# A change to a kernel

A Trainium2 kernel in raw Bass. Each change is traced through the code before it is run; then its result is given, and at the end why.

## The inputs

From the reference program:

~~~python
kernel_name = 'mk_xattn_ffn_d1_seqx_r8_38d9ca'
~~~

The reference program's inputs, by name, type and shape:

~~~text
x: float32 [8, 256, 256]
ctx_2048: float32 [8, 1601, 256]
L0_xattn_W_fc: float32 [256, 256]
L0_xattn_b_fc: float32 [256]
L0_xattn_W_q: float32 [256, 256]
L0_xattn_b_q: float32 [256]
L0_xattn_W_k: float32 [256, 256]
L0_xattn_b_k: float32 [256]
L0_xattn_W_v: float32 [256, 256, 1, 1]
L0_xattn_b_v: float32 [256]
L0_ffn_gate_w: float32 [256, 8]
L0_ffn_base_gate_up: float32 [256, 1024]
L0_ffn_base_down: float32 [512, 256]
L0_ffn_expert_gate_up: float32 [8, 256, 1024]
L0_ffn_expert_down: float32 [8, 512, 256]
~~~

## The kernel

This version passes the check below.

~~~python
from contextlib import ExitStack
import concourse.bass as bass
from concourse import mybir
F32 = mybir.dt.float32
F32R = mybir.dt.float32r
ALU = mybir.AluOpType
ACT = mybir.ActivationFunctionType
AX = mybir.AxisListType
P = 128
B = 8
NQ = 256
NK = 1601
D = 256
KC = D // P
H = 16
DH = D // H
PAIRS = H // 2
EPS = 1e-5
QT = NQ // P
KT = -(-NK // P)
VS = DH + 1
VW = H * VS + 32 - VS
CHUNKS = [(0, NQ)] + [(o, 256) for o in range(0, NK - 65, 256)] + [(NK - 66, 66)]
NCH = len(CHUNKS)
RANGES = [(0, 402), (402, 400), (802, 400), (NK - 400, 400)]
HQ = H * QT
GROUPS = 4
STEPS = GROUPS * KT
def side_order():
    chunk = [("turn", 0), ("fc", 0), ("resid", 0), ("fc", 1), ("proj", 0)]
    for c in range(2, NCH):
        chunk += [("fc", c), ("proj", c - 1), ("val", c - 1)]
    chunk += [("proj", NCH - 1), ("val", NCH - 1)]
    score = [("score", n) for n in range(len(RANGES) * HQ)]
    need = [next(c for c in range(1, NCH) if min(CHUNKS[c][0] + CHUNKS[c][1], NK) >= o + w) for o, w in RANGES]
    steps = [[] for _ in range(STEPS)]
    done, nc_, ns_ = {}, 0, 0
    for s in range(STEPS - 3):
        while nc_ < len(chunk) and nc_ <= s * 0.9:
            steps[s].append(chunk[nc_])
            done[chunk[nc_]] = s
            nc_ += 1
        left = STEPS - 4 - s
        quota = -(-(len(score) - ns_) // max(left, 1)) if s >= 10 else 0
        quota = min(quota, 4)
        for _ in range(quota):
            if ns_ < len(score) and s >= done.get(("proj", need[ns_ // HQ]), STEPS) + 3:
                steps[s].append(score[ns_])
                ns_ += 1
    assert nc_ == len(chunk) and ns_ == len(score), (nc_, ns_)
    steps[STEPS - 2].append(("turnmax", 0))
    return steps
SIDE = side_order()
UNITS = [u for step in SIDE for u in step]
NU = len(UNITS)
UNIT_AT = {u: n for n, u in enumerate(UNITS)}
assert NU % 2 == 0
FIRST_UNIT = [sum(len(x) for x in SIDE[:s]) for s in range(STEPS + 1)]
STACK_DMAS = {c: 24 if c == 0 else 12 for c in range(NCH)}
STACK_SUM = [16 * sum(STACK_DMAS[i] for i in range(c)) for c in range(NCH + 1)]
def key_tile(kt):
    k0 = kt * P
    c = min(1 + k0 // 256, NCH - 1)
    return c, k0 - CHUNKS[c][0], min(P, NK - k0)
def setup(nc, t, x, weights, w_q, b_v):
    with ExitStack() as tmp:
        wraw = tmp.enter_context(nc.sbuf_tensor("wraw", [P, 3, KC, D], F32))
        xall = tmp.enter_context(nc.sbuf_tensor("xall", [P, B * QT, D], F32))
        stats = tmp.enter_context(nc.sbuf_tensor("stats", [P, B * QT, 6], F32))
        mv = tmp.enter_context(nc.sbuf_tensor("mv", [P, B * QT, 2], F32))
        half = tmp.enter_context(nc.sbuf_tensor("half", [P, B * QT], F32))
        vare = tmp.enter_context(nc.sbuf_tensor("vare", [P, B * QT], F32))
        w_in = [tmp.enter_context(nc.semaphore(f"w_in{i}")) for i in range(3)]
        x_all_in = tmp.enter_context(nc.semaphore("x_all_in"))
        small_in = tmp.enter_context(nc.semaphore("small_in"))
        w_hi_done = tmp.enter_context(nc.semaphore("w_hi_done"))
        w_lo_done = tmp.enter_context(nc.semaphore("w_lo_done"))
        stats_done = tmp.enter_context(nc.semaphore("stats_done"))
        var_done = tmp.enter_context(nc.semaphore("var_done"))
        rstd_done = tmp.enter_context(nc.semaphore("rstd_done"))
        set_done = tmp.enter_context(nc.semaphore("set_done"))
        ones_done = tmp.enter_context(nc.semaphore("ones_done"))
        with nc.Block() as block:
            @block.sync
            def _(sp):
                sp.dma_start(xall[:, :, :], x.rearrange("b (t p) d -> p (b t) d", p=P)).then_inc(x_all_in, 16)
                for i, w in enumerate(weights):
                    sp.dma_start(wraw[:, i, :, :], w.rearrange("(c p) n -> p c n", p=P)).then_inc(w_in[i], 16)
                for i, bias in enumerate(t.bias_in):
                    sp.dma_start(t.bias[:, i, :], bias.rearrange("(c p) -> p c", p=P),
                                 allow_slow_non_contiguous=True).then_inc(small_in, 16)
                sp.dma_start(t.bv[:, :], b_v.partition_broadcast(P)).then_inc(small_in, 16)
                sp.dma_start(t.wq[:, :, :], w_q.rearrange("(c p) n -> p c n", p=P)).then_inc(small_in, 16)
                sp.wait_ge(small_in, 16 * (len(t.bias_in) + 2))
            @block.gpsimd
            def _(pool):
                pool.memset(t.ident[:, :], 0.0).then_inc(set_done, 1)
                pool.memset(half[:, :], -0.5).then_inc(set_done, 1)
                pool.wait_ge(set_done, 1)
                pool.affine_select(out=t.ident[:, :], in_=t.ident[:, :], compare_op=ALU.not_equal, fill=1.0,
                                   base=0, pattern=[[-1, P]], channel_multiplier=1).then_inc(set_done, 1)
                for par in range(2):
                    pool.wait_ge(set_done, 3 + 3 * par)
                    pool.memset(t.qst[par][:, :, :].bitcast(F32), 0.0).then_inc(set_done, 1)
                    pool.wait_ge(set_done, 4 + 3 * par)
                    pool.memset(t.kst[par][96:97, :, :].bitcast(F32), 1.0).then_inc(set_done, 1)
                    pool.wait_ge(set_done, 5 + 3 * par)
                    pool.memset(t.v[par][:, :, :], 1.0).then_inc(set_done, 1)
                pool.wait_ge(var_done, 1)
                pool.wait_ge(set_done, 2)
                pool.tensor_tensor(t.rstd[:, :], vare[:, :], half[:, :], ALU.pow).then_inc(rstd_done, 1)
                pool.wait_ge(rstd_done, 1)
                pool.wait_ge(set_done, 9)
            @block.vector
            def _(dve):
                dve.wait_ge(x_all_in, 16)
                for i in range(B * QT):
                    dve.bn_stats(stats[:, i, :], xall[:, i, :]).then_inc(stats_done, 1)
                dve.wait_ge(stats_done, B * QT)
                for i in range(B * QT):
                    dve.bn_aggr(mv[:, i, :], stats[:, i, :]).then_inc(stats_done, 1)
                dve.wait_ge(stats_done, 2 * B * QT)
                dve.tensor_scalar(vare[:, :], mv[:, :, 1], EPS, None, ALU.add).then_inc(var_done, 1)
                dve.tensor_copy(t.mean[:, :], mv[:, :, 0]).then_inc(var_done, 1)
                for i in range(3):
                    dve.wait_ge(w_hi_done, i + 1)
                    dve.tensor_tensor(t.wlo[:, i, :, :], wraw[:, i, :, :], t.whi[:, i, :, :].bitcast(F32),
                                      ALU.subtract).then_inc(w_lo_done, 1)
                dve.wait_ge(w_lo_done, 3)
                dve.wait_ge(var_done, 2)
            @block.scalar
            def _(act):
                for i in range(3):
                    act.wait_ge(w_in[i], 16)
                    act.activation(t.whi[:, i, :, :], wraw[:, i, :, :], ACT.Copy).then_inc(w_hi_done, 1)
def attention(nc, t, x, ctx_t, x1):
    with ExitStack() as ctx:
        def sb(name, shape, dt):
            return ctx.enter_context(nc.sbuf_tensor(name, shape, dt))
        def sem(name):
            return ctx.enter_context(nc.semaphore(name))
        raw = sb("raw", [P, KC, 256], F32)
        chi = sb("chi", [P, KC, 256], F32R)
        clo = sb("clo", [P, KC, 256], F32R)
        fc = sb("fc", [P, KC, 256], F32)
        fhi = sb("fhi", [P, KC, 256], F32R)
        flo = sb("flo", [P, KC, 256], F32R)
        phi = sb("phi", [P, KC, 256], F32R)
        plo = sb("plo", [P, KC, 256], F32R)
        xn = fc
        res = [sb(f"res{i}", [P, QT, D], F32) for i in range(2)]
        prob = [sb(f"prob{i}", [P, 4 * NQ], F32) for i in range(2)]
        accsb = sb("accsb", [P, NQ], F32)
        att = accsb[:, 0:P].rearrange("p (q j d) -> p q j d", q=QT, d=DH)
        rec = sb("rec", [P, QT, 4], F32)
        mx = sb("mx", [P, HQ, len(RANGES)], F32)
        mxr = sb("mxr", [P, HQ], F32)
        mrow = sb("mrow", [HQ, P], F32R)
        st = [ctx.enter_context(nc.psum_tensor(f"st{i}", [P, 4 * NQ], F32)) for i in range(2)]
        acc = [ctx.enter_context(nc.psum_tensor(f"acc{i}", [P, 512], F32)) for i in range(2)]
        side = [ctx.enter_context(nc.psum_tensor(f"side{i}", [P, 512], F32)) for i in range(2)]
        side_full = sem("side_full")
        side_free = [sem("side_free0"), sem("side_free1")]
        raw_in = sem("raw_in")
        x_in = sem("x_in")
        xn_done = sem("xn_done")
        xb_done = sem("xb_done")
        hi_c = sem("hi_c")
        lo_c = sem("lo_c")
        hi_f = sem("hi_f")
        lo_f = sem("lo_f")
        phi_done = sem("phi_done")
        stack_in = sem("stack_in")
        row_in = sem("row_in")
        mx_done = sem("mx_done")
        st_full = sem("st_full")
        exp_done = sem("exp_done")
        pv_done = sem("pv_done")
        acc_out = sem("acc_out")
        ot_full = sem("ot_full")
        rec_done = sem("rec_done")
        norm_done = sem("norm_done")
        x1_ready = sem("x1_ready")
        x1_out = sem("x1_out")
        def after(eng, s, value, first):
            if not first:
                eng.wait_ge(s, value)
        def unit_full(eng, b, n):
            eng.wait_ge(side_full, b * NU + n + 1)
        def unit_out(eng, b, n):
            eng.wait_ge(side_free[n % 2], b * (NU // 2) + n // 2 + 1)
        def pe_unit(pe, b, par, n, first):
            kind, c = UNITS[n]
            bank = side[n % 2]
            after(pe, side_free[n % 2], b * (NU // 2) + n // 2, first and n < 2)
            if kind == "turn":
                pe.wait_ge(xn_done, QT * b + QT)
                for k in range(KC):
                    for q in range(QT):
                        mm = pe.transpose(bank[:, (k * QT + q) * P:(k * QT + q + 1) * P],
                                          xn[:, q, k * P:(k + 1) * P], t.ident[:, :])
            elif kind == "resid":
                unit_out(pe, b, UNIT_AT["fc", 0])
                for q in range(QT):
                    for k in range(KC):
                        mm = pe.transpose(bank[:, q * D + k * P:q * D + (k + 1) * P],
                                          fc[:, k, q * P:(q + 1) * P], t.ident[:, :])
            elif kind == "proj" and c == 0:
                for m in range(KC):
                    for k in range(KC):
                        mm = pe.matmul(bank[:, m * 256:m * 256 + NQ], t.wq[:, k, m * P:(m + 1) * P], fc[:, k, :],
                                       start=(k == 0), stop=(k == KC - 1))
            elif kind in ("fc", "proj"):
                w = CHUNKS[c][1]
                if kind == "fc":
                    pe.wait_ge(lo_c, NCH * b + c + 1)
                    wi, hi, lo = 0, chi, clo
                else:
                    pe.wait_ge(lo_f, (NCH - 1) * b + c)
                    wi, hi, lo = 1, fhi, flo
                for m in range(KC):
                    i = 0
                    for k in range(KC):
                        for wt, mov in ((t.whi, hi), (t.whi, lo), (t.wlo, hi)):
                            mm = pe.matmul(bank[:, m * 256:m * 256 + w], wt[:, wi, k, m * P:(m + 1) * P],
                                           mov[:, k, 0:w], start=(i == 0), stop=(i == 3 * KC - 1))
                            i += 1
            elif kind == "val":
                pe.wait_ge(lo_f, (NCH - 1) * b + c)
                tiles = [kt for kt in range(KT) if key_tile(kt)[0] == c]
                for j, kt in enumerate(tiles):
                    _, o, rows = key_tile(kt)
                    i = 0
                    for k in range(KC):
                        for a, wt in ((fhi, t.whi), (fhi, t.wlo), (flo, t.whi)):
                            mm = pe.matmul(bank[0:rows, j * D:(j + 1) * D], a[:, k, o:o + rows],
                                           wt[:, 2, k, :], start=(i == 0), stop=(i == 3 * KC - 1))
                            i += 1
            elif kind == "score":
                r, hq = divmod(c, HQ)
                if hq == 0:
                    o, w = RANGES[r]
                    last = next(i for i in range(1, NCH) if min(CHUNKS[i][0] + CHUNKS[i][1], NK) >= o + w)
                    pe.wait_ge(stack_in, b * STACK_SUM[NCH] + STACK_SUM[last + 1])
                o, w = RANGES[r]
                mm = pe.matmul(bank[:, 0:w], t.qst[par][0:96, hq // 4, (hq % 4) * P:(hq % 4 + 1) * P],
                               t.kst[par][0:96, hq // 4, o:o + w], start=True, stop=True)
            else:
                pe.wait_ge(mx_done, b + 1)
                mm = pe.transpose(bank[0:HQ, 0:P], mxr[:, :], t.ident[:, :])
            mm.then_inc(side_full, 1)
        def act_chunk_high(act, c):
            w = CHUNKS[c][1]
            act.activation(chi[:, :, 0:w], raw[:, :, 0:w], ACT.Copy).then_inc(hi_c, 1)
        def act_fc_high(act, b, c):
            w = CHUNKS[c][1]
            unit_out(act, b, UNIT_AT["fc", c])
            act.activation(fhi[:, :, 0:w], fc[:, :, 0:w], ACT.Copy).then_inc(hi_f, 1)
        def act_unit(act, b, par, n, first):
            kind, c = UNITS[n]
            bank = side[n % 2]
            if kind in ("resid", "score"):
                return
            unit_full(act, b, n)
            if kind == "turn":
                after(act, lo_c, NCH * b, first)
                act.activation(raw[:, :, :], bank[:, :].rearrange("p (k q) -> p k q", k=KC),
                               ACT.Copy).then_inc(side_free[n % 2], 1)
                unit_out(act, b, n)
                act_chunk_high(act, 0)
            elif kind == "fc":
                w = CHUNKS[c][1]
                if c == 1:
                    unit_full(act, b, UNIT_AT["proj", 0])
                else:
                    after(act, lo_f, (NCH - 1) * b + max(c - 1, 0), first and c == 0)
                for m in range(KC):
                    op = act.activation(fc[:, m, 0:w], bank[:, m * 256:m * 256 + w], ACT.Relu,
                                        bias=t.bias[:, 0, m:m + 1])
                op.then_inc(side_free[n % 2], 1)
                if c + 1 < NCH:
                    act.wait_ge(raw_in, 16 * ((NCH - 1) * b + c + 1))
                    act_chunk_high(act, c + 1)
                if c == 1:
                    act_fc_high(act, b, 1)
            elif kind == "proj":
                w = CHUNKS[c][1]
                after(act, stack_in, b * STACK_SUM[NCH] + STACK_SUM[c], first and c == 0)
                for m in range(KC):
                    op = act.activation(phi[:, m, 0:w], bank[:, m * 256:m * 256 + w], ACT.Identity,
                                        bias=t.bias[:, 1 if c == 0 else 2, m:m + 1])
                op.then_inc(phi_done, 1)
            elif kind == "val":
                tiles = [kt for kt in range(KT) if key_tile(kt)[0] == c]
                rows = key_tile(tiles[0])[2]
                k = len(tiles)
                dst = t.v[par][0:rows, tiles[0]:tiles[0] + k, 0:H * VS].rearrange("p k (h s) -> p k h s", s=VS)
                act.activation(dst[:, :, :, 0:DH],
                               bank[0:rows, 0:k * D].rearrange("p (k h s) -> p k h s", k=k, s=DH),
                               ACT.Copy).then_inc(side_free[n % 2], 1)
                if c + 1 < NCH:
                    act_fc_high(act, b, c + 1)
            else:
                after(act, row_in, 16 * b, first)
                act.activation(mrow[:, :], bank[0:HQ, 0:P], ACT.Copy, scale=-1.0).then_inc(side_free[n % 2], 1)
        def dve_unit(dve, b, par, n):
            kind, c = UNITS[n]
            bank = side[n % 2]
            if kind == "resid":
                unit_full(dve, b, n)
                dve.wait_ge(xb_done, b + 1)
                dve.tensor_tensor(res[par][:, :, :], bank[:, :].rearrange("p (q d) -> p q d", q=QT),
                                  res[par][:, :, :], ALU.add).then_inc(side_free[n % 2], 1)
            elif kind == "proj":
                w = CHUNKS[c][1]
                dve.wait_ge(phi_done, NCH * b + c + 1)
                for m in range(KC):
                    op = dve.scalar_tensor_tensor(plo[:, m, 0:w], in0=bank[:, m * 256:m * 256 + w],
                                                  scalar=t.bias[:, 1 if c == 0 else 2, m:m + 1],
                                                  in1=phi[:, m, 0:w].bitcast(F32), op0=ALU.add, op1=ALU.subtract)
                op.then_inc(side_free[n % 2], 1)
            elif kind == "score":
                r, hq = divmod(c, HQ)
                unit_full(dve, b, n)
                dve.tensor_reduce(mx[:, hq, r:r + 1], bank[:, 0:RANGES[r][1]], AX.X, ALU.max)\
                   .then_inc(side_free[n % 2], 1)
                if c == len(RANGES) * HQ - 1:
                    unit_out(dve, b, n)
                    unit_out(dve, b, n - 1)
                    dve.tensor_reduce(mxr[:, :], mx[:, :, :], AX.X, ALU.max).then_inc(mx_done, 1)
        def dve_normalise_input(dve, b, par):
            dve.wait_ge(x_in, 16 * (b + 1))
            for q in range(QT):
                mean, rstd = t.mean[:, bass.ds(QT * b + q, 1)], t.rstd[:, bass.ds(QT * b + q, 1)]
                dve.tensor_scalar(xn[:, q, :], res[par][:, q, :], mean, rstd, ALU.subtract, ALU.mult).then_inc(xn_done, 1)
        def pool_side(pool, b, par, first):
            def low_chunk(c):
                w = CHUNKS[c][1]
                pool.wait_ge(hi_c, NCH * b + c + 1)
                pool.tensor_tensor(clo[:, :, 0:w], raw[:, :, 0:w], chi[:, :, 0:w].bitcast(F32),
                                   ALU.subtract).then_inc(lo_c, 1)
            def low_fc(c):
                w = CHUNKS[c][1]
                pool.wait_ge(hi_f, (NCH - 1) * b + c)
                pool.tensor_tensor(flo[:, :, 0:w], fc[:, :, 0:w], fhi[:, :, 0:w].bitcast(F32),
                                   ALU.subtract).then_inc(lo_f, 1)
            pool.wait_ge(xn_done, QT * (b + 1))
            for q in range(QT):
                op = pool.tensor_tensor(res[par][:, q, :], res[par][:, q, :], t.bv[:, :], ALU.add)
            op.then_inc(xb_done, 1)
            low_chunk(0)
            for c in range(NCH):
                if c + 1 < NCH:
                    low_chunk(c + 1)
                if c > 0:
                    low_fc(c)
        def sp_load_x(sp, b, par, first):
            after(sp, x1_out, 16 * (b - 1), first)
            sp.dma_start(res[par][:, :, :], x[b].rearrange("(t p) d -> p t d", p=P)).then_inc(x_in, 16)
        def sp_side(sp, b, par):
            for c in range(1, NCH):
                o, w = CHUNKS[c]
                sp.wait_ge(lo_c, NCH * b + c)
                sp.dma_start(raw[:, :, 0:w], ctx_t[b].rearrange("(k p) n -> p k n", p=P)[:, :, o:o + w])\
                  .then_inc(raw_in, 16)
                if c >= 2:
                    sp_stack(sp, b, par, c - 2)
            sp_stack(sp, b, par, NCH - 2)
            sp_stack(sp, b, par, NCH - 1)
            unit_out(sp, b, UNIT_AT["turnmax", 0])
            sp.dma_start(t.qst[par][96:97, :, :].rearrange("p a n -> p (a n)").bitcast(F32),
                         mrow[:, :].bitcast(F32)).then_inc(row_in, 16)
        def sp_stack(sp, b, par, c):
            unit_out(sp, b, UNIT_AT["proj", c])
            for g in range(3):
                for p in range(4):
                    if c == 0:
                        part = (phi, phi, plo)[g]
                        for j in range(2):
                            dst = t.qst[par][32 * g + 16 * j:32 * g + 16 * j + 16, p::4, j * NQ:(j + 1) * NQ]
                            src = part[32 * p + 16 * j:32 * p + 16 * j + 16, :, 0:NQ]
                            sp.dma_start(dst.bitcast(F32), src.bitcast(F32)).then_inc(stack_in, 16)
                    else:
                        o, w = CHUNKS[c]
                        lead = max(CHUNKS[c - 1][0] + CHUNKS[c - 1][1] - o, 0) if c > 1 else 0
                        part = (phi, plo, phi)[g]
                        dst = t.kst[par][32 * g:32 * g + 32, p::4, o + lead:o + w]
                        src = part[32 * p:32 * p + 32, :, lead:w]
                        sp.dma_start(dst.bitcast(F32), src.bitcast(F32)).then_inc(stack_in, 16)
        def pe_scores(pe, b, par, s, first):
            g, kt = divmod(s, KT)
            rows = key_tile(kt)[2]
            if s == 0:
                pe.wait_ge(row_in, 16 * (b + 1))
            after(pe, exp_done, STEPS * b + s - 1, first and s < 2)
            for i in range(2):
                mm = pe.matmul(st[s % 2][0:rows, i * 2 * NQ:(i + 1) * 2 * NQ],
                               t.kst[par][0:97, 2 * g + i, kt * P:kt * P + rows],
                               t.qst[par][0:97, 2 * g + i, :], start=True, stop=True)
            mm.then_inc(st_full, 1)
        def pe_values(pe, b, par, s, first):
            g, kt = divmod(s, KT)
            rows = key_tile(kt)[2]
            pe.wait_ge(exp_done, STEPS * b + s + 1)
            if kt == 0:
                after(pe, norm_done, GROUPS * b + g - 1, first and g < 2)
            for j in range(4):
                h = 4 * g + j
                mm = pe.matmul(acc[g % 2][32 * j:32 * j + 32, 0:NQ], t.v[par][0:rows, kt, VS * h:VS * h + 32],
                               prob[s % 2][0:rows, j * NQ:(j + 1) * NQ], start=(kt == 0), stop=(kt == KT - 1))
            mm.then_inc(pv_done, 1)
        def pe_turn_out(pe, b, g):
            pe.wait_ge(acc_out, GROUPS * b + g + 1)
            for q in range(QT):
                mm = pe.transpose(acc[g % 2][:, NQ + q * P:NQ + (q + 1) * P], accsb[:, q * P:(q + 1) * P],
                                  t.ident[:, :])
            mm.then_inc(ot_full, 1)
        def dve_acc_out(dve, b, g, first):
            dve.wait_ge(pv_done, STEPS * b + KT * (g + 1))
            after(dve, ot_full, GROUPS * b + g, first and g == 0)
            after(dve, x1_ready, GROUPS * b + g, first and g == 0)
            dve.tensor_copy(accsb[:, :], acc[g % 2][:, 0:NQ]).then_inc(acc_out, 1)
        def dve_normalise(dve, b, par, g):
            dve.wait_ge(ot_full, GROUPS * b + g + 1)
            o = acc[g % 2][:, NQ:2 * NQ].rearrange("p (q j s) -> p q j s", q=QT, s=32)
            dve.reciprocal(rec[:, :, :], o[:, :, :, DH]).then_inc(rec_done, 1)
            dve.wait_ge(rec_done, GROUPS * b + g + 1)
            dve.tensor_tensor(att, o[:, :, :, 0:DH],
                              rec[:, :, :].unsqueeze(3).broadcast_to([P, QT, 4, DH]),
                              ALU.mult).then_inc(norm_done, 1)
            dve.wait_ge(norm_done, GROUPS * b + g + 1)
            r = res[par][:, :, g * 4 * DH:(g + 1) * 4 * DH]
            dve.tensor_tensor(r, r, att.rearrange("p q j s -> p q (j s)"), ALU.add)\
               .then_inc(x1_ready, 1)
        def sp_store(sp, b, par):
            sp.wait_ge(x1_ready, GROUPS * (b + 1))
            sp.dma_start(x1[b].rearrange("(t p) d -> p t d", p=P), res[par][:, :, :]).then_inc(x1_out, 16)
        def batches(eng, body):
            body(0, 0, True, False)
            with eng.Fori(0, B // 2 - 1) as i:
                body(2 * i + 1, 1, False, False)
                body(2 * i + 2, 0, False, False)
            body(B - 1, 1, False, True)
        with nc.Block() as block:
            @block.sync
            def _(sp):
                def body(b, par, first, last):
                    if not last:
                        sp_load_x(sp, b + 1, 1 - par, first)
                        sp_side(sp, b + 1, 1 - par)
                    sp_store(sp, b, par)
                sp_load_x(sp, 0, 0, True)
                sp_side(sp, 0, 0)
                batches(sp, body)
                sp.wait_ge(x1_out, 16 * B)
            @block.gpsimd
            def _(pool):
                pool_side(pool, 0, 0, True)
                with pool.Fori(0, B // 2 - 1) as i:
                    pool_side(pool, 2 * i + 1, 1, False)
                    pool_side(pool, 2 * i + 2, 0, False)
                pool_side(pool, B - 1, 1, False)
            @block.scalar
            def _(act):
                def body(b, par, first, last):
                    for s in range(STEPS):
                        rows = key_tile(s % KT)[2]
                        act.wait_ge(st_full, STEPS * b + s + 1)
                        if not (first and s < 2):
                            act.wait_ge(pv_done, STEPS * b + s - 1)
                        act.activation(prob[s % 2][0:rows, :], st[s % 2][0:rows, :], ACT.Exp,
                                       scale=float(DH) ** -0.5).then_inc(exp_done, 1)
                        if not last:
                            for n in range(FIRST_UNIT[s], FIRST_UNIT[s + 1]):
                                act_unit(act, b + 1, 1 - par, n, False)
                for n in range(NU):
                    act_unit(act, 0, 0, n, True)
                batches(act, body)
            @block.vector
            def _(dve):
                def body(b, par, first, last):
                    if not last:
                        dve_normalise_input(dve, b + 1, 1 - par)
                    for s in range(STEPS):
                        g, kt = divmod(s, KT)
                        if kt == 1 and g > 0:
                            dve_acc_out(dve, b, g - 1, first)
                        if kt == 3 and g > 0:
                            dve_normalise(dve, b, par, g - 1)
                        if not last:
                            for n in range(FIRST_UNIT[s], FIRST_UNIT[s + 1]):
                                dve_unit(dve, b + 1, 1 - par, n)
                    dve_acc_out(dve, b, GROUPS - 1, first)
                    dve_normalise(dve, b, par, GROUPS - 1)
                dve_normalise_input(dve, 0, 0)
                for n in range(NU):
                    dve_unit(dve, 0, 0, n)
                batches(dve, body)
            @block.tensor
            def _(pe):
                def body(b, par, first, last):
                    for s in range(STEPS):
                        g, kt = divmod(s, KT)
                        pe_scores(pe, b, par, s, first)
                        lo, hi = FIRST_UNIT[s], FIRST_UNIT[s + 1]
                        mid = (lo + hi) // 2
                        if not last:
                            for n in range(lo, mid):
                                pe_unit(pe, b + 1, 1 - par, n, False)
                        if s > 0:
                            pe_values(pe, b, par, s - 1, first)
                        if kt == 2 and g > 0:
                            pe_turn_out(pe, b, g - 1)
                        if not last:
                            for n in range(mid, hi):
                                pe_unit(pe, b + 1, 1 - par, n, False)
                    pe_values(pe, b, par, STEPS - 1, first)
                    pe_turn_out(pe, b, GROUPS - 1)
                for n in range(NU):
                    pe_unit(pe, 0, 0, n, True)
                batches(pe, body)
I = 512
E = 8
FT = I // P
T = B * NQ // P
TW = 512
TC = B * NQ // TW
def ffn(nc, ident, x1, gate_w, gate_up, down, out):
    with ExitStack() as ctx:
        def sb(name, shape, dt):
            return ctx.enter_context(nc.sbuf_tensor(name, shape, dt))
        def sem(name):
            return ctx.enter_context(nc.semaphore(name))
        y = sb("y", [P, T, D], F32)
        stats = sb("stats2", [P, T, 6], F32)
        mv = sb("mv2", [P, T, 2], F32)
        vare = sb("vare2", [P, T], F32)
        half = sb("half2", [P, T], F32)
        rstd = sb("rstd2", [P, T], F32)
        xn = sb("xn2", [P, 2, D], F32)
        xnt = sb("xnt", [P, KC, T * P], F32)
        gw = sb("gw", [P, KC, E], F32)
        lt = sb("lt", [E, T * P], F32)
        top = sb("top", [P, T], F32)
        ex = sb("ex", [P, T, E], F32)
        pr = sb("pr", [P, T, E], F32)
        beats = sb("beats", [P, T, E, E], F32)
        rank = sb("rank", [P, T, E], F32)
        comb = sb("comb", [P, T, E + 1], F32)
        wgu = [sb(f"wgu{i}", [P, KC, 2 * I], F32) for i in range(2)]
        wdn = [sb(f"wdn{i}", [P, FT, D], F32) for i in range(2)]
        sil = [sb(f"sil{i}", [P, TW], F32) for i in range(2)]
        h = [sb(f"h{i}", [P, FT, TW], F32) for i in range(2)]
        pg = [ctx.enter_context(nc.psum_tensor(f"pg{i}", [P, TW], F32)) for i in range(2)]
        pu = [ctx.enter_context(nc.psum_tensor(f"pu{i}", [P, TW], F32)) for i in range(2)]
        py = [ctx.enter_context(nc.psum_tensor(f"py{i}", [P, D], F32)) for i in range(4)]
        y_in = sem("y_in")
        gw_in = sem("gw_in")
        w_in = [sem("ew_in0"), sem("ew_in1")]
        out_done = sem("out_done")
        st_done = sem("st_done")
        v_done = sem("v_done")
        half_done = sem("half_done")
        r_done = sem("r_done")
        n_done = sem("n_done")
        turned = sem("turned")
        xnt_done = sem("xnt_done")
        logit_full = sem("logit_full")
        lt_done = sem("lt_done")
        lt_turned = sem("lt_turned")
        chain = sem("chain")
        sub_done = sem("sub_done")
        exp_done = sem("gate_exp_done")
        comb_done = sem("comb_done")
        g_full = sem("g_full")
        sil_done = sem("sil_done")
        h_done = sem("h_done")
        y_full = sem("y_full")
        y_done = sem("y_done")
        def after(eng, s, value, first):
            if not first:
                eng.wait_ge(s, value)
        def experts(eng, body):
            body(0, 0, True)
            body(1, 1, False)
            with eng.Fori(1, E // 2) as i:
                body(2 * i, 0, False)
                body(2 * i + 1, 1, False)
            body(E, 0, False)
        with nc.Block() as block:
            @block.sync
            def _(sp):
                sp.dma_start(y[:, :, :], x1.rearrange("b (t p) d -> p (b t) d", p=P)).then_inc(y_in, 16)
                sp.dma_start(gw[:, :, :], gate_w.rearrange("(k p) e -> p k e", p=P)).then_inc(gw_in, 16)
                def load(e, par, first):
                    after(sp, y_full, T * (e - 1), first)
                    sp.dma_start(wgu[par][:, :, :], gate_up[e].rearrange("(k p) n -> p k n", p=P))\
                      .then_inc(w_in[par], 16)
                    sp.dma_start(wdn[par][:, :, :], down[e].rearrange("(k p) n -> p k n", p=P))\
                      .then_inc(w_in[par], 16)
                load(0, 0, True)
                load(1, 1, True)
                with sp.Fori(1, E // 2) as i:
                    load(2 * i, 0, False)
                    load(2 * i + 1, 1, False)
                load(E, 0, False)
                sp.wait_ge(y_done, (E + 1) * T)
                sp.dma_start(out.rearrange("b (t p) d -> p (b t) d", p=P), y[:, :, :]).then_inc(out_done, 16)
                sp.wait_ge(out_done, 16)
            @block.gpsimd
            def _(pool):
                pool.memset(half[:, :], -0.5).then_inc(half_done, 1)
                pool.memset(comb[:, :, E:E + 1], 1.0).then_inc(half_done, 1)
                pool.wait_ge(half_done, 1)
                pool.wait_ge(v_done, 1)
                pool.tensor_tensor(rstd[:, :], vare[:, :], half[:, :], ALU.pow).then_inc(r_done, 1)
            @block.vector
            def _(dve):
                links = [0]
                def link(op):
                    links[0] += 1
                    op.then_inc(chain, 1)
                    dve.wait_ge(chain, links[0])
                dve.wait_ge(y_in, 16)
                for i in range(T):
                    dve.bn_stats(stats[:, i, :], y[:, i, :]).then_inc(st_done, 1)
                dve.wait_ge(st_done, T)
                for i in range(T):
                    dve.bn_aggr(mv[:, i, :], stats[:, i, :]).then_inc(st_done, 1)
                dve.wait_ge(st_done, 2 * T)
                dve.tensor_scalar(vare[:, :], mv[:, :, 1], EPS, None, ALU.add).then_inc(v_done, 1)
                dve.wait_ge(r_done, 1)
                for i in range(T):
                    if i >= 2:
                        dve.wait_ge(turned, i - 1)
                    dve.tensor_scalar(xn[:, i % 2, :], y[:, i, :], mv[:, i, 0:1], rstd[:, i:i + 1],
                                      ALU.subtract, ALU.mult).then_inc(n_done, 1)
                dve.wait_ge(lt_turned, 1)
                logits = pg[0][:, 0:T * E].rearrange("p (t e) -> p t e", e=E)
                link(dve.tensor_reduce(top[:, :], logits, AX.X, ALU.max))
                dve.tensor_tensor(ex[:, :, :], logits, top[:, :].unsqueeze(2).broadcast_to([P, T, E]),
                                  ALU.subtract).then_inc(sub_done, 1)
                dve.wait_ge(exp_done, 1)
                link(dve.tensor_reduce(top[:, :], ex[:, :, :], AX.X, ALU.add))
                link(dve.reciprocal(top[:, :], top[:, :]))
                link(dve.tensor_tensor(pr[:, :, :], ex[:, :, :], top[:, :].unsqueeze(2).broadcast_to([P, T, E]),
                                       ALU.mult))
                for e in range(E):
                    if e > 0:
                        dve.tensor_tensor(beats[:, :, e, 0:e], pr[:, :, e:e + 1].broadcast_to([P, T, e]),
                                          pr[:, :, 0:e], ALU.is_gt)
                    op = dve.tensor_tensor(beats[:, :, e, e:E], pr[:, :, e:e + 1].broadcast_to([P, T, E - e]),
                                           pr[:, :, e:E], ALU.is_ge)
                link(op)
                link(dve.tensor_reduce(rank[:, :, :], beats[:, :, :, :].rearrange("p t a b -> p t b a"), AX.X,
                                       ALU.add))
                link(dve.scalar_tensor_tensor(comb[:, :, 0:E], in0=rank[:, :, :], scalar=2.5, in1=pr[:, :, :],
                                              op0=ALU.is_lt, op1=ALU.mult))
                link(dve.tensor_reduce(top[:, :], comb[:, :, 0:E], AX.X, ALU.add))
                link(dve.reciprocal(top[:, :], top[:, :]))
                link(dve.tensor_tensor(comb[:, :, 0:E], comb[:, :, 0:E],
                                       top[:, :].unsqueeze(2).broadcast_to([P, T, E]), ALU.mult))
                dve.wait_ge(half_done, 2)
                def body(e, par, first):
                    for c in range(TC):
                        n = TC * e + c
                        for f in range(FT):
                            dve.wait_ge(sil_done, FT * n + f + 1)
                            if f == 0:
                                after(dve, y_full, 4 * (n - 1), first and c < 2)
                            dve.tensor_tensor(h[c % 2][:, f, :], sil[f % 2][:, :], pu[f % 2][:, :],
                                              ALU.mult).then_inc(h_done, 1)
                        for q in range(4):
                            t = 4 * c + q
                            dve.wait_ge(y_full, 4 * n + q + 1)
                            w = comb[:, t, :][:, bass.ds(e, 1)]
                            dve.scalar_tensor_tensor(y[:, t, :], in0=py[q][:, :], scalar=w, in1=y[:, t, :],
                                                     op0=ALU.mult, op1=ALU.add).then_inc(y_done, 1)
                experts(dve, body)
            @block.scalar
            def _(act):
                for i in range(T):
                    act.wait_ge(turned, i + 1)
                    act.activation(xnt[:, :, i * P:(i + 1) * P],
                                   py[i % 4][:, :].rearrange("p (k q) -> p k q", k=KC), ACT.Copy)\
                       .then_inc(xnt_done, 1)
                for c in range(TC):
                    act.wait_ge(logit_full, c + 1)
                    act.activation(lt[:, c * TW:(c + 1) * TW], pu[c % 2][0:E, :], ACT.Copy).then_inc(lt_done, 1)
                act.wait_ge(sub_done, 1)
                act.activation(ex[:, :, :], ex[:, :, :], ACT.Exp).then_inc(exp_done, 1)
                def body(e, par, first):
                    for c in range(TC):
                        n = TC * e + c
                        for f in range(FT):
                            act.wait_ge(g_full, FT * n + f + 1)
                            after(act, h_done, FT * n + f - 1, first and c == 0 and f < 2)
                            act.activation(sil[f % 2][:, :], pg[f % 2][:, :], ACT.Silu).then_inc(sil_done, 1)
                experts(act, body)
            @block.tensor
            def _(pe):
                for i in range(T):
                    pe.wait_ge(n_done, i + 1)
                    if i >= 4:
                        pe.wait_ge(xnt_done, i - 3)
                    for k in range(KC):
                        mm = pe.transpose(py[i % 4][:, k * P:(k + 1) * P], xn[:, i % 2, k * P:(k + 1) * P],
                                          ident[:, :])
                    mm.then_inc(turned, 1)
                pe.wait_ge(gw_in, 16)
                pe.wait_ge(xnt_done, T)
                for c in range(TC):
                    if c >= 2:
                        pe.wait_ge(lt_done, c - 1)
                    for k in range(KC):
                        mm = pe.matmul(pu[c % 2][0:E, :], gw[:, k, :], xnt[:, k, c * TW:(c + 1) * TW],
                                       start=(k == 0), stop=(k == KC - 1))
                    mm.then_inc(logit_full, 1)
                pe.wait_ge(lt_done, TC)
                for i in range(T):
                    mm = pe.transpose(pg[0][:, i * E:(i + 1) * E], lt[:, i * P:(i + 1) * P], ident[0:E, 0:E])
                mm.then_inc(lt_turned, 1)
                pe.wait_ge(sub_done, 1)
                def body(e, par, first):
                    pe.wait_ge(w_in[par], 16 * (e + 2 - par))
                    for c in range(TC):
                        n = TC * e + c
                        for f in range(FT):
                            after(pe, h_done, FT * n + f - 1, first and c == 0 and f < 2)
                            for dst, o in ((pg[f % 2], f * P), (pu[f % 2], I + f * P)):
                                for k in range(KC):
                                    mm = pe.matmul(dst[:, :], wgu[par][:, k, o:o + P],
                                                   xnt[:, k, c * TW:(c + 1) * TW], start=(k == 0),
                                                   stop=(k == KC - 1))
                            mm.then_inc(g_full, 1)
                        pe.wait_ge(h_done, FT * (n + 1))
                        for q in range(4):
                            after(pe, y_done, 4 * (n - 1) + q + 1, first and c == 0)
                            for f in range(FT):
                                mm = pe.matmul(py[q][:, :], h[c % 2][:, f, q * P:(q + 1) * P], wdn[par][:, f, :],
                                               start=(f == 0), stop=(f == FT - 1))
                            mm.then_inc(y_full, 1)
                experts(pe, body)
class Kept:
    pass
def attend(nc, x, ctx_t, w_fc, b_fc, w_q, b_q, w_k, b_k, w_v, b_v, x1, ident):
    with ExitStack() as ctx:
        def sb(name, shape, dt):
            return ctx.enter_context(nc.sbuf_tensor(name, shape, dt))
        t = Kept()
        t.kst = [sb(f"kst{i}", [P, PAIRS, NK], F32R) for i in range(2)]
        t.qst = [sb(f"qst{i}", [P, PAIRS, 2 * NQ], F32R) for i in range(2)]
        t.v = [sb(f"v{i}", [P, KT, VW], F32) for i in range(2)]
        t.whi = sb("whi", [P, 3, KC, D], F32R)
        t.wlo = sb("wlo", [P, 3, KC, D], F32R)
        t.wq = sb("wq", [P, KC, D], F32)
        t.bias = sb("bias", [P, 3, KC], F32)
        t.bias_in = [b_fc, b_q, b_k]
        t.bv = sb("bv", [P, D], F32)
        t.ident = ident
        t.mean = sb("mean", [P, B * QT], F32)
        t.rstd = sb("rstd", [P, B * QT], F32)
        setup(nc, t, x, [w_fc, w_k, w_v], w_q, b_v)
        attention(nc, t, x, ctx_t, x1)
def program(nc, x, ctx_t, w_fc, b_fc, w_q, b_q, w_k, b_k, w_v, b_v, gate_w, gate_up, down, out):
    x1 = nc.dram_tensor("x1", [B, NQ, D], F32).ap()
    with nc.sbuf_tensor("ident", [P, P], F32) as ident:
        attend(nc, x, ctx_t, w_fc, b_fc, w_q, b_q, w_k, b_k, w_v, b_v, x1, ident)
        ffn(nc, ident, x1, gate_w, gate_up, down, out)
def kernel(**inputs):
    import numpy as np
    import concourse.bacc as bacc
    from concourse.bass_utils import run_bass_kernel_spmd
    a = {n: np.asarray(v) for n, v in inputs.items()}
    arrays = {
        "x": a["x"],
        "ctx_t": np.ascontiguousarray(a["ctx_2048"].transpose(0, 2, 1)),
        "w_fc": np.ascontiguousarray(a["L0_xattn_W_fc"].T), "b_fc": a["L0_xattn_b_fc"],
        "w_q": np.ascontiguousarray(a["L0_xattn_W_q"].T), "b_q": a["L0_xattn_b_q"],
        "w_k": np.ascontiguousarray(a["L0_xattn_W_k"].T), "b_k": a["L0_xattn_b_k"],
        "w_v": np.ascontiguousarray(a["L0_xattn_W_v"].reshape(D, D).T), "b_v": a["L0_xattn_b_v"],
        "gate_w": a["L0_ffn_gate_w"],
        "gate_up": np.concatenate([a["L0_ffn_expert_gate_up"], a["L0_ffn_base_gate_up"][None]]),
        "down": np.concatenate([a["L0_ffn_expert_down"], a["L0_ffn_base_down"][None]]),
    }
    nc = bacc.Bacc("TRN2", target_bir_lowering=False, num_devices=1)
    ins = [nc.dram_tensor(n, v.shape, mybir.dt.from_np(v.dtype), kind="ExternalInput").ap()
           for n, v in arrays.items()]
    out = nc.dram_tensor("out", (B, NQ, D), F32, kind="ExternalOutput").ap()
    program(nc, *ins, out)
    r = run_bass_kernel_spmd(nc, [arrays], core_ids=[0])
    return r.results[0]["out"]
~~~

## The check

Each version is built for the chip and then run in the instruction-level simulator with its race detector on. The run must end, and the outputs must be finite and agree with the reference within bounds. A version can fail by a data race, a semaphore race, a deadlock, NaN or inf, wrong values, a read of memory that it has not written, or a refusal by the build. The simulator fills memory that was never written with NaN and refuses most reads of bytes that still belong to an earlier tile.

## Change 1, to the kernel above

~~~diff
--- before.py
+++ after.py
@@ -26,8 +26,9 @@
 HQ = H * QT
 GROUPS = 4
 STEPS = GROUPS * KT
+CHUNK_RATE = 0.75
 def side_order():
-    chunk = [("turn", 0), ("fc", 0), ("resid", 0), ("fc", 1), ("proj", 0)]
+    chunk = [("turn", 0), ("fc", 0), ("resid", 0), ("proj", 0), ("fc", 1)]
     for c in range(2, NCH):
         chunk += [("fc", c), ("proj", c - 1), ("val", c - 1)]
     chunk += [("proj", NCH - 1), ("val", NCH - 1)]
@@ -36,13 +37,13 @@
     steps = [[] for _ in range(STEPS)]
     done, nc_, ns_ = {}, 0, 0
     for s in range(STEPS - 3):
-        while nc_ < len(chunk) and nc_ <= s * 0.9:
+        while nc_ < len(chunk) and nc_ <= s * CHUNK_RATE:
             steps[s].append(chunk[nc_])
             done[chunk[nc_]] = s
             nc_ += 1
         left = STEPS - 4 - s
         quota = -(-(len(score) - ns_) // max(left, 1)) if s >= 10 else 0
-        quota = min(quota, 4)
+        quota = min(quota, 5)
         for _ in range(quota):
             if ns_ < len(score) and s >= done.get(("proj", need[ns_ // HQ]), STEPS) + 3:
                 steps[s].append(score[ns_])
@@ -249,6 +250,11 @@
                 pe.wait_ge(mx_done, b + 1)
                 mm = pe.transpose(bank[0:HQ, 0:P], mxr[:, :], t.ident[:, :])
             mm.then_inc(side_full, 1)
+        def act_load(act, b, c):
+            o, w = CHUNKS[c]
+            act.wait_ge(lo_c, NCH * b + c)
+            act.dma_start(raw[:, :, 0:w], ctx_t[b].rearrange("(k p) n -> p k n", p=P)[:, :, o:o + w])\
+               .then_inc(raw_in, 16)
         def act_chunk_high(act, c):
             w = CHUNKS[c][1]
             act.activation(chi[:, :, 0:w], raw[:, :, 0:w], ACT.Copy).then_inc(hi_c, 1)
@@ -268,6 +274,7 @@
                                ACT.Copy).then_inc(side_free[n % 2], 1)
                 unit_out(act, b, n)
                 act_chunk_high(act, 0)
+                act_load(act, b, 1)
             elif kind == "fc":
                 w = CHUNKS[c][1]
                 if c == 1:
@@ -283,6 +290,8 @@
                     act_chunk_high(act, c + 1)
                 if c == 1:
                     act_fc_high(act, b, 1)
+                if c == 0:
+                    act_load(act, b, 2)
             elif kind == "proj":
                 w = CHUNKS[c][1]
                 after(act, stack_in, b * STACK_SUM[NCH] + STACK_SUM[c], first and c == 0)
@@ -290,6 +299,8 @@
                     op = act.activation(phi[:, m, 0:w], bank[:, m * 256:m * 256 + w], ACT.Identity,
                                         bias=t.bias[:, 1 if c == 0 else 2, m:m + 1])
                 op.then_inc(phi_done, 1)
+                if c + 3 < NCH:
+                    act_load(act, b, c + 3)
             elif kind == "val":
                 tiles = [kt for kt in range(KT) if key_tile(kt)[0] == c]
                 rows = key_tile(tiles[0])[2]
@@ -358,15 +369,8 @@
             after(sp, x1_out, 16 * (b - 1), first)
             sp.dma_start(res[par][:, :, :], x[b].rearrange("(t p) d -> p t d", p=P)).then_inc(x_in, 16)
         def sp_side(sp, b, par):
-            for c in range(1, NCH):
-                o, w = CHUNKS[c]
-                sp.wait_ge(lo_c, NCH * b + c)
-                sp.dma_start(raw[:, :, 0:w], ctx_t[b].rearrange("(k p) n -> p k n", p=P)[:, :, o:o + w])\
-                  .then_inc(raw_in, 16)
-                if c >= 2:
-                    sp_stack(sp, b, par, c - 2)
-            sp_stack(sp, b, par, NCH - 2)
-            sp_stack(sp, b, par, NCH - 1)
+            for c in range(NCH):
+                sp_stack(sp, b, par, c)
             unit_out(sp, b, UNIT_AT["turnmax", 0])
             sp.dma_start(t.qst[par][96:97, :, :].rearrange("p a n -> p (a n)").bitcast(F32),
                          mrow[:, :].bitcast(F32)).then_inc(row_in, 16)
~~~

### Trace

1. The diff in order.
   - `CHUNK_RATE = 0.75` is added, and it replaces 0.9 in the `side_order` loop.
   - The chunk list puts `("proj", 0)` before `("fc", 1)`, so the unit numbers, and the parity of `side[n % 2]` and `side_free`, change for those two.
   - The score quota cap goes from 4 to 5.
   - `act_load` is new: it waits on `lo_c`, loads `raw` from the ACT queue and increments `raw_in` by 16.
   - Calls are added: `act_load(act, b, 1)` after turn, `act_load(act, b, 2)` at the end of fc 0, and `act_load(act, b, c + 3)` in proj c when `c + 3 < NCH`.
   - `sp_side` loses its loads, with their `lo_c` waits, and keeps `sp_stack` for c = 0..7, then the `mrow` row copy.

2. Constants. `range(0, 1536, 256)` gives six chunks, so with chunk 0 and the tail at 1535, NCH = 8. KT = 13 and STEPS = 52. The chunk list has 5 + 18 + 2 = 25 entries.

3. Does the schedule still meet the assertion?
   - Entry 24 is placed at s = 32, since 0.75·32 = 24.
   - proj 2 is entry 9 (s = 12), so range 0 scores may start at s = 15. There the quota is ceil(128/33) = 4, which gives 32 scores by s = 22.
   - Range 1 needs proj 4 (entry 15, s = 20), open at 23. Range 2 needs proj 5 (entry 18, s = 24), open at 27 and reached at 31. Range 3 needs proj 7 (entry 23, s = 31), open at 34 and reached at 39.
   - From s = 39 the quotas are 4,4,4,4,4,3,3,3,3, which sum to 32 and end at s = 47.
   - All 128 are placed. NU = 25 + 128 + 1 = 154, which is even. The builder's assertions hold, and the cap of 5 is never the binding value.

4. Units 0 to 4 are now turn 0, fc 0, resid 0, proj 0, fc 1. Does proj 0 still read a finished `fc`? On PE, resid comes first and carries `unit_out(pe, b, UNIT_AT["fc", 0])`, the only wait for ACT's Relu writes. proj 0 follows it on the same queue, and its own wait `side_free[1]` ≥ 1 also covers fc 0. ACT's fc 1 overwrites `fc` only after `unit_full(act, b, UNIT_AT["proj", 0])`, and `side_full` at 4 covers resid as well. That pair is ordered.

5. Is `raw` safe under the new loads? Load 1 waits for `lo_c` ≥ 8b+1. Pool increments it after `pool.wait_ge(hi_c, NCH * b + c + 1)`, so both the ACT read for `chi` and the Pool read of `raw` are complete. The ACT copy into `chi` comes behind `raw_in`. SP no longer touches `raw`, so only ACT's DMAs increment `raw_in`, and load 2 is issued after the wait for load 1's 16. A DMA started from ACT is legal as HWDGE by the Trainium skill's DMA page, and the types match (F32 to F32).

6. The new waits now sit inside ACT's own instruction order, so each `lo_c` wait must be met by an `act_chunk_high` already issued. Hand run for b = 0 in the prologue, `for n in range(NU): act_unit(act, 0, 0, n, True)`:
   - n = 0, turn: `act_chunk_high(act, 0)` takes `hi_c` to 1. Pool has `xn_done` = 2 from DVE, runs `low_chunk(0)`, and `lo_c` = 1. `act_load(1)` waits for 1 and passes; `raw_in` becomes 16.
   - n = 1, fc 0: PE waited for `lo_c` ≥ 1. ACT writes `fc`, waits for `raw_in` ≥ 16, and `act_chunk_high(act, 1)` takes `hi_c` to 2. Pool's c = 0 trip runs `low_chunk(1)`, so `lo_c` = 2. `act_load(2)` waits for 2 and passes; `raw_in` becomes 32.
   - n = 2, resid: ACT returns at once.
   - n = 3, proj 0: ACT writes `phi`, `phi_done` = 1. Then `c + 3 < NCH` is 3 < 8, and `act_load(act, 0, 3)` waits for `lo_c` ≥ 3.

7. Who can supply the third `lo_c`? Only Pool's `low_chunk(2)`, which first executes `pool.wait_ge(hi_c, 3)`. The third `hi_c` increment comes from `act_chunk_high(act, 2)`, called only in the fc branch with c = 1, through `act_chunk_high(act, c + 1)`. That is unit n = 4, behind the wait in ACT's program order. ACT therefore waits for Pool, and Pool waits for an instruction ACT has not reached.

8. Could Pool get there some other way? In the c = 1 trip Pool calls `low_chunk(2)` before `low_fc(1)`, and `low_fc` would not change `lo_c` anyway. `lo_c` is a counter with no other increment, so it stays at 2. PE may run fc 1 (n = 4) after proj 0: `lo_c` ≥ 2 holds, and `side_free[0]` ≥ 2 comes from turn and resid. That raises `side_full` but neither `hi_c` nor `lo_c`. SP runs `sp_stack(0)` and then waits for proj 1, which PE cannot reach. Nothing breaks the cycle.

9. Would the other loads have the same trouble? proj 1 loads chunk 4 and waits for `lo_c` ≥ 4, which needs `act_chunk_high(3)` from fc 2; fc 2 precedes proj 1 in the list. proj 4 loads chunk 7 and needs chunk 6's high part from fc 5 (entry 14), before proj 4 (entry 15). Only the moved proj 0 is on the wrong side of its fc unit, and it is met in the very first prologue.

10. Does any race come before the stop? At proj 0, PE writes `side[1]` after fc 0 is drained by `side_free[1]`. ACT reads it after `side_full` ≥ 4, and DVE reads it only after `phi_done`, so the two readers do not overlap. `sp_stack(0)` waits for `side_free[1]` ≥ 2, which follows DVE's `plo`, itself behind `phi`. PE's fc 1 writes `side[0]` only after DVE's resid read. In the executed prefix every access is ordered.

11. Weighing. Space is unchanged and the build's assertions hold. The forecast is a hang that occurs on every schedule: ACT at `lo_c` ≥ 3 inside proj 0 of batch 0, Pool at `hi_c` ≥ 3, with the remaining engines stopping behind them. No earlier fault stands in front of it.

Verdict before the run: it deadlocks (chance of passing: 2 in 100).

### Result

The version deadlocked.

~~~text
DeadlockException: Deadlock detected!
simulate(): machine quiescent with 53 timeline(s) still parked — deadlock:
  core 0 I-187: parked on SemWait { wait: SyncWait { sync_type: semaphore, id: 113, ant_name: Some("side_free0"), wait_mode: sem_ge_imm, wait_value: Some(4), wait_reg: None }, receive_overhead_ns: 0 }
  core 0 I-2638: parked on SemWait { wait: SyncWait { sync_type: semaphore, id: 123, ant_name: Some("phi_done"), wait_mode: sem_ge_imm, wait_value: Some(2), wait_reg: None }, receive_overhead_ns: 7 }
  core 0 I-4650: parked on SemWait { wait: SyncWait { sync_type: semaphore, id: 120, ant_name: Some("lo_c"), wait_mode: sem_ge_imm, wait_value: Some(3), wait_reg: None }, receive_overhead_ns: 29 }
[cut]
~~~

## Trying a fix

Step 7 found it: `lo_c` 3 fits ACT's load 3 (or PE's fc 2); `side_free0` 4 is SP awaiting proj 1, `phi_done` 2 is DVE there. Pool's line is likely cut. Load 3 must follow `act_chunk_high(act, 2)` in fc 1, so the new unit order can stay.

~~~diff
--- before.py
+++ after.py
@@ -291,6 +291,6 @@
                 if c == 1:
                     act_fc_high(act, b, 1)
-                if c == 0:
-                    act_load(act, b, 2)
+                if c < 2:
+                    act_load(act, b, c + 2)
             elif kind == "proj":
                 w = CHUNKS[c][1]
@@ -300,5 +300,5 @@
                                         bias=t.bias[:, 1 if c == 0 else 2, m:m + 1])
                 op.then_inc(phi_done, 1)
-                if c + 3 < NCH:
+                if 0 < c < NCH - 3:
                     act_load(act, b, c + 3)
             elif kind == "val":
~~~

In fc 1 the third `hi_c` increment now precedes the wait, so Pool can supply `lo_c` 3. Loads 1 to 7 are still issued once each, in order, giving seven `raw_in` increments of 16 per batch. For proj c, Pool needs the high part of chunk c + 2 from fc c + 1 and `hi_f` from the earlier val (fc 1 for c = 1), both behind ACT already. The remaining risk is the dynamic loads from ACT inside the batch loop, which the stopped run never reached. Chance of passing: 90 in 100.

The patched version passed the check.

The run confirms that the program ends, that the detector reports no race, and that the dynamic loads from ACT inside the batch loop work in the simulator; the patched version was not run on a chip. The patch cures the fault. It gives up only the issue of load 3 in proj 0, which now follows in fc 1; the unit order, rate and other ACT loads stay. The hunks were tested together.

## Why change 1 failed

The deciding rule comes from the code: one engine's program order against a counter. A wait can be met only if no increment that it needs depends on a later instruction of the waiting engine. Before the change SP made the same `lo_c` wait in `sp_side`, so ACT stayed free to reach fc 1. A chip should hang too (not run); the Trainium skill's page on debugging hangs names unsatisfiable semaphore waits as a cause.

The trace in hindsight. The forecast was right, and steps 6 and 7 decided it. One phrase is false: step 4 calls resid's `unit_out` "the only wait for ACT's Relu writes", but proj 0's own `side_free[1]` ≥ 1 also covers fc 0, as that step goes on to state. The result agrees with step 8 on where SP stops. The pass of the patched version bears out step 9: the loads in proj 1 to proj 4 stayed where they were.

To carry over. When DMA issues with their semaphore waits move from a separate queue into a compute engine's instruction stream, or the unit order there changes, check for each wait that nothing the awaited count depends on comes later in the same engine's program order.
